# Double-buffering the per-chunk selection bits and loading them one chunk earlier

A Trainium2 kernel in raw Bass, reviewed for correctness before it was run.

## The reference

~~~python
import numpy as np
import jax
import jax.numpy as jnp
def _softmax(x, axis=-1):
    return jax.nn.softmax(x, axis=axis)
def _gelu(x):
    return jax.nn.gelu(x, approximate=True)
def _silu(x):
    return jax.nn.silu(x)
def _sigmoid(x):
    return jax.nn.sigmoid(x)
def _layernorm(x, axis=-1, eps=1e-05):
    m = jnp.mean(x, axis=axis, keepdims=True)
    v = jnp.var(x, axis=axis, keepdims=True)
    return (x - m) / jnp.sqrt(v + eps)
def _scatter_add(tgt, idx, src, axis=0):
    return tgt.at[idx].add(src)
def _segment_sum(src, seg, n):
    return jax.ops.segment_sum(src, seg, n)
kernel_name = 'mk_dlrm_tower_d1_rec_r8_124cbe'
def setup_inputs(seed: int=0):
    np.random.seed(seed)
    _w = jnp.asarray
    def _rec_inputs():
        import jax
        import jax.numpy as jnp
        _tk = jax.random.key(seed)
        dense_ctx = jax.random.normal(jax.random.fold_in(_tk, 190), (2048, 16), jnp.float32)
        ids = jnp.stack([jax.random.randint(jax.random.fold_in(_tk, 200 + f), (2048,), 0, v, jnp.int32) for f, v in enumerate([125000, 1000, 125000, 1000, 125000, 1000, 1000, 1000, 1250, 125000, 125000, 1250, 12500, 125000, 1000, 125000, 1250, 1000, 125000, 1250, 1000, 125000, 1000, 1250, 125000, 1250, 12500, 12500, 12500, 1000, 1250, 125000, 125000, 1000, 12500, 1250, 1000, 1250, 1000, 125000, 1000, 125000, 1250, 1250, 1000, 12500, 12500, 1250, 1000, 1250])], axis=1)
        tbl_0 = 0.05 * jax.random.normal(jax.random.fold_in(_tk, 500 + 0), (125000, 16), jnp.float32)
        tbl_1 = 0.05 * jax.random.normal(jax.random.fold_in(_tk, 500 + 1), (1000, 16), jnp.float32)
        tbl_2 = 0.05 * jax.random.normal(jax.random.fold_in(_tk, 500 + 2), (125000, 16), jnp.float32)
        tbl_3 = 0.05 * jax.random.normal(jax.random.fold_in(_tk, 500 + 3), (1000, 16), jnp.float32)
        tbl_4 = 0.05 * jax.random.normal(jax.random.fold_in(_tk, 500 + 4), (125000, 16), jnp.float32)
        tbl_5 = 0.05 * jax.random.normal(jax.random.fold_in(_tk, 500 + 5), (1000, 16), jnp.float32)
        tbl_6 = 0.05 * jax.random.normal(jax.random.fold_in(_tk, 500 + 6), (1000, 16), jnp.float32)
        tbl_7 = 0.05 * jax.random.normal(jax.random.fold_in(_tk, 500 + 7), (1000, 16), jnp.float32)
        tbl_8 = 0.05 * jax.random.normal(jax.random.fold_in(_tk, 500 + 8), (1250, 16), jnp.float32)
        tbl_9 = 0.05 * jax.random.normal(jax.random.fold_in(_tk, 500 + 9), (125000, 16), jnp.float32)
        tbl_10 = 0.05 * jax.random.normal(jax.random.fold_in(_tk, 500 + 10), (125000, 16), jnp.float32)
        tbl_11 = 0.05 * jax.random.normal(jax.random.fold_in(_tk, 500 + 11), (1250, 16), jnp.float32)
        tbl_12 = 0.05 * jax.random.normal(jax.random.fold_in(_tk, 500 + 12), (12500, 16), jnp.float32)
        tbl_13 = 0.05 * jax.random.normal(jax.random.fold_in(_tk, 500 + 13), (125000, 16), jnp.float32)
        tbl_14 = 0.05 * jax.random.normal(jax.random.fold_in(_tk, 500 + 14), (1000, 16), jnp.float32)
        tbl_15 = 0.05 * jax.random.normal(jax.random.fold_in(_tk, 500 + 15), (125000, 16), jnp.float32)
        tbl_16 = 0.05 * jax.random.normal(jax.random.fold_in(_tk, 500 + 16), (1250, 16), jnp.float32)
        tbl_17 = 0.05 * jax.random.normal(jax.random.fold_in(_tk, 500 + 17), (1000, 16), jnp.float32)
        tbl_18 = 0.05 * jax.random.normal(jax.random.fold_in(_tk, 500 + 18), (125000, 16), jnp.float32)
        tbl_19 = 0.05 * jax.random.normal(jax.random.fold_in(_tk, 500 + 19), (1250, 16), jnp.float32)
        tbl_20 = 0.05 * jax.random.normal(jax.random.fold_in(_tk, 500 + 20), (1000, 16), jnp.float32)
        tbl_21 = 0.05 * jax.random.normal(jax.random.fold_in(_tk, 500 + 21), (125000, 16), jnp.float32)
        tbl_22 = 0.05 * jax.random.normal(jax.random.fold_in(_tk, 500 + 22), (1000, 16), jnp.float32)
        tbl_23 = 0.05 * jax.random.normal(jax.random.fold_in(_tk, 500 + 23), (1250, 16), jnp.float32)
        tbl_24 = 0.05 * jax.random.normal(jax.random.fold_in(_tk, 500 + 24), (125000, 16), jnp.float32)
        tbl_25 = 0.05 * jax.random.normal(jax.random.fold_in(_tk, 500 + 25), (1250, 16), jnp.float32)
        tbl_26 = 0.05 * jax.random.normal(jax.random.fold_in(_tk, 500 + 26), (12500, 16), jnp.float32)
        tbl_27 = 0.05 * jax.random.normal(jax.random.fold_in(_tk, 500 + 27), (12500, 16), jnp.float32)
        tbl_28 = 0.05 * jax.random.normal(jax.random.fold_in(_tk, 500 + 28), (12500, 16), jnp.float32)
        tbl_29 = 0.05 * jax.random.normal(jax.random.fold_in(_tk, 500 + 29), (1000, 16), jnp.float32)
        tbl_30 = 0.05 * jax.random.normal(jax.random.fold_in(_tk, 500 + 30), (1250, 16), jnp.float32)
        tbl_31 = 0.05 * jax.random.normal(jax.random.fold_in(_tk, 500 + 31), (125000, 16), jnp.float32)
        tbl_32 = 0.05 * jax.random.normal(jax.random.fold_in(_tk, 500 + 32), (125000, 16), jnp.float32)
        tbl_33 = 0.05 * jax.random.normal(jax.random.fold_in(_tk, 500 + 33), (1000, 16), jnp.float32)
        tbl_34 = 0.05 * jax.random.normal(jax.random.fold_in(_tk, 500 + 34), (12500, 16), jnp.float32)
        tbl_35 = 0.05 * jax.random.normal(jax.random.fold_in(_tk, 500 + 35), (1250, 16), jnp.float32)
        tbl_36 = 0.05 * jax.random.normal(jax.random.fold_in(_tk, 500 + 36), (1000, 16), jnp.float32)
        tbl_37 = 0.05 * jax.random.normal(jax.random.fold_in(_tk, 500 + 37), (1250, 16), jnp.float32)
        tbl_38 = 0.05 * jax.random.normal(jax.random.fold_in(_tk, 500 + 38), (1000, 16), jnp.float32)
        tbl_39 = 0.05 * jax.random.normal(jax.random.fold_in(_tk, 500 + 39), (125000, 16), jnp.float32)
        tbl_40 = 0.05 * jax.random.normal(jax.random.fold_in(_tk, 500 + 40), (1000, 16), jnp.float32)
        tbl_41 = 0.05 * jax.random.normal(jax.random.fold_in(_tk, 500 + 41), (125000, 16), jnp.float32)
        tbl_42 = 0.05 * jax.random.normal(jax.random.fold_in(_tk, 500 + 42), (1250, 16), jnp.float32)
        tbl_43 = 0.05 * jax.random.normal(jax.random.fold_in(_tk, 500 + 43), (1250, 16), jnp.float32)
        tbl_44 = 0.05 * jax.random.normal(jax.random.fold_in(_tk, 500 + 44), (1000, 16), jnp.float32)
        tbl_45 = 0.05 * jax.random.normal(jax.random.fold_in(_tk, 500 + 45), (12500, 16), jnp.float32)
        tbl_46 = 0.05 * jax.random.normal(jax.random.fold_in(_tk, 500 + 46), (12500, 16), jnp.float32)
        tbl_47 = 0.05 * jax.random.normal(jax.random.fold_in(_tk, 500 + 47), (1250, 16), jnp.float32)
        tbl_48 = 0.05 * jax.random.normal(jax.random.fold_in(_tk, 500 + 48), (1000, 16), jnp.float32)
        tbl_49 = 0.05 * jax.random.normal(jax.random.fold_in(_tk, 500 + 49), (1250, 16), jnp.float32)
        _rk = jax.random.fold_in(_tk, 7)
        W_top1 = 0.0283866 * jax.random.normal(jax.random.fold_in(_tk, 801), (1241, 512), jnp.float32)
        W_top2 = 0.0441942 * jax.random.normal(jax.random.fold_in(_tk, 802), (512, 256), jnp.float32)
        W_top3 = 0.0625 * jax.random.normal(jax.random.fold_in(_tk, 803), (256, 1), jnp.float32)
        b_top1 = jnp.zeros((512,), jnp.float32)
        b_top2 = jnp.zeros((256,), jnp.float32)
        return (dense_ctx, ids, tbl_0, tbl_1, tbl_2, tbl_3, tbl_4, tbl_5, tbl_6, tbl_7, tbl_8, tbl_9, tbl_10, tbl_11, tbl_12, tbl_13, tbl_14, tbl_15, tbl_16, tbl_17, tbl_18, tbl_19, tbl_20, tbl_21, tbl_22, tbl_23, tbl_24, tbl_25, tbl_26, tbl_27, tbl_28, tbl_29, tbl_30, tbl_31, tbl_32, tbl_33, tbl_34, tbl_35, tbl_36, tbl_37, tbl_38, tbl_39, tbl_40, tbl_41, tbl_42, tbl_43, tbl_44, tbl_45, tbl_46, tbl_47, tbl_48, tbl_49, W_top1, b_top1, W_top2, b_top2, W_top3)
    dense_ctx, ids, tbl_0, tbl_1, tbl_2, tbl_3, tbl_4, tbl_5, tbl_6, tbl_7, tbl_8, tbl_9, tbl_10, tbl_11, tbl_12, tbl_13, tbl_14, tbl_15, tbl_16, tbl_17, tbl_18, tbl_19, tbl_20, tbl_21, tbl_22, tbl_23, tbl_24, tbl_25, tbl_26, tbl_27, tbl_28, tbl_29, tbl_30, tbl_31, tbl_32, tbl_33, tbl_34, tbl_35, tbl_36, tbl_37, tbl_38, tbl_39, tbl_40, tbl_41, tbl_42, tbl_43, tbl_44, tbl_45, tbl_46, tbl_47, tbl_48, tbl_49, W_top1, b_top1, W_top2, b_top2, W_top3 = _rec_inputs()
    def _L0_rec_setup():
        import jax, jax.numpy as jnp
        import numpy as np
        _NUM_FIELDS = 50
        _I_IDX, _J_IDX = np.triu_indices(_NUM_FIELDS, k=1)
        key = jax.random.key(seed)
        x = jax.random.normal(key, (2048, _NUM_FIELDS, 16), dtype=jnp.float32)
        return {'x': x}
    _L0_rec_all = _L0_rec_setup()
    _L0_rec_in = {k: v for k, v in _L0_rec_all.items() if k in ()}
    del _L0_rec_all
    return {'dense_ctx': dense_ctx, 'ids': ids, 'tbl_0': tbl_0, 'tbl_1': tbl_1, 'tbl_2': tbl_2, 'tbl_3': tbl_3, 'tbl_4': tbl_4, 'tbl_5': tbl_5, 'tbl_6': tbl_6, 'tbl_7': tbl_7, 'tbl_8': tbl_8, 'tbl_9': tbl_9, 'tbl_10': tbl_10, 'tbl_11': tbl_11, 'tbl_12': tbl_12, 'tbl_13': tbl_13, 'tbl_14': tbl_14, 'tbl_15': tbl_15, 'tbl_16': tbl_16, 'tbl_17': tbl_17, 'tbl_18': tbl_18, 'tbl_19': tbl_19, 'tbl_20': tbl_20, 'tbl_21': tbl_21, 'tbl_22': tbl_22, 'tbl_23': tbl_23, 'tbl_24': tbl_24, 'tbl_25': tbl_25, 'tbl_26': tbl_26, 'tbl_27': tbl_27, 'tbl_28': tbl_28, 'tbl_29': tbl_29, 'tbl_30': tbl_30, 'tbl_31': tbl_31, 'tbl_32': tbl_32, 'tbl_33': tbl_33, 'tbl_34': tbl_34, 'tbl_35': tbl_35, 'tbl_36': tbl_36, 'tbl_37': tbl_37, 'tbl_38': tbl_38, 'tbl_39': tbl_39, 'tbl_40': tbl_40, 'tbl_41': tbl_41, 'tbl_42': tbl_42, 'tbl_43': tbl_43, 'tbl_44': tbl_44, 'tbl_45': tbl_45, 'tbl_46': tbl_46, 'tbl_47': tbl_47, 'tbl_48': tbl_48, 'tbl_49': tbl_49, 'W_top1': W_top1, 'b_top1': b_top1, 'W_top2': W_top2, 'b_top2': b_top2, 'W_top3': W_top3}
def reference(dense_ctx, ids, tbl_0, tbl_1, tbl_2, tbl_3, tbl_4, tbl_5, tbl_6, tbl_7, tbl_8, tbl_9, tbl_10, tbl_11, tbl_12, tbl_13, tbl_14, tbl_15, tbl_16, tbl_17, tbl_18, tbl_19, tbl_20, tbl_21, tbl_22, tbl_23, tbl_24, tbl_25, tbl_26, tbl_27, tbl_28, tbl_29, tbl_30, tbl_31, tbl_32, tbl_33, tbl_34, tbl_35, tbl_36, tbl_37, tbl_38, tbl_39, tbl_40, tbl_41, tbl_42, tbl_43, tbl_44, tbl_45, tbl_46, tbl_47, tbl_48, tbl_49, W_top1, b_top1, W_top2, b_top2, W_top3):
    import jax
    import jax.numpy as jnp
    def _L0_rec_ref(x):
        import jax, jax.numpy as jnp
        import numpy as np
        _NUM_FIELDS = 50
        _I_IDX, _J_IDX = np.triu_indices(_NUM_FIELDS, k=1)
        gram = jnp.einsum('bid,bjd->bij', x, x)
        return gram[:, _I_IDX, _J_IDX]
    e = jnp.stack([tbl_0[ids[:, 0]], tbl_1[ids[:, 1]], tbl_2[ids[:, 2]], tbl_3[ids[:, 3]], tbl_4[ids[:, 4]], tbl_5[ids[:, 5]], tbl_6[ids[:, 6]], tbl_7[ids[:, 7]], tbl_8[ids[:, 8]], tbl_9[ids[:, 9]], tbl_10[ids[:, 10]], tbl_11[ids[:, 11]], tbl_12[ids[:, 12]], tbl_13[ids[:, 13]], tbl_14[ids[:, 14]], tbl_15[ids[:, 15]], tbl_16[ids[:, 16]], tbl_17[ids[:, 17]], tbl_18[ids[:, 18]], tbl_19[ids[:, 19]], tbl_20[ids[:, 20]], tbl_21[ids[:, 21]], tbl_22[ids[:, 22]], tbl_23[ids[:, 23]], tbl_24[ids[:, 24]], tbl_25[ids[:, 25]], tbl_26[ids[:, 26]], tbl_27[ids[:, 27]], tbl_28[ids[:, 28]], tbl_29[ids[:, 29]], tbl_30[ids[:, 30]], tbl_31[ids[:, 31]], tbl_32[ids[:, 32]], tbl_33[ids[:, 33]], tbl_34[ids[:, 34]], tbl_35[ids[:, 35]], tbl_36[ids[:, 36]], tbl_37[ids[:, 37]], tbl_38[ids[:, 38]], tbl_39[ids[:, 39]], tbl_40[ids[:, 40]], tbl_41[ids[:, 41]], tbl_42[ids[:, 42]], tbl_43[ids[:, 43]], tbl_44[ids[:, 44]], tbl_45[ids[:, 45]], tbl_46[ids[:, 46]], tbl_47[ids[:, 47]], tbl_48[ids[:, 48]], tbl_49[ids[:, 49]]], axis=1)
    z = _L0_rec_ref(e)
    z = z.reshape(z.shape[0], -1)
    h = jnp.concatenate([z, dense_ctx], axis=1)
    h = jnp.maximum(h @ W_top1 + b_top1, 0.0)
    h = jnp.maximum(h @ W_top2 + b_top2, 0.0)
    y = h @ W_top3
    return y
_drawn_inputs = setup_inputs
def setup_inputs(seed=0):
    import zlib
    import numpy as np
    out = dict(_drawn_inputs(seed))
    spreads = {'b_top1': (0.0, 0.1), 'b_top2': (0.0, 0.1)}
    factors = {'tbl_0': 5.28,
     'tbl_1': 5.064,
     'tbl_2': 4.573,
     'tbl_3': 4.888,
     'tbl_4': 4.547,
     'tbl_5': 5.155,
     'tbl_6': 4.591,
     'tbl_7': 4.628,
     'tbl_8': 4.946,
     'tbl_9': 4.733,
     'tbl_10': 4.869,
     'tbl_11': 4.682,
     'tbl_12': 4.651,
     'tbl_13': 4.652,
     'tbl_14': 4.907,
     'tbl_15': 4.546,
     'tbl_16': 5.106,
     'tbl_17': 4.425,
     'tbl_18': 5.122,
     'tbl_19': 5.033,
     'tbl_20': 4.705,
     'tbl_21': 4.83,
     'tbl_22': 4.947,
     'tbl_23': 5.099,
     'tbl_24': 4.853,
     'tbl_25': 4.969,
     'tbl_26': 4.868,
     'tbl_27': 5.177,
     'tbl_28': 4.673,
     'tbl_29': 5.063,
     'tbl_30': 5.446,
     'tbl_31': 5.581,
     'tbl_32': 5.003,
     'tbl_33': 4.868,
     'tbl_34': 5.439,
     'tbl_35': 4.65,
     'tbl_36': 4.569,
     'tbl_37': 4.85,
     'tbl_38': 4.752,
     'tbl_39': 4.706,
     'tbl_40': 4.711,
     'tbl_41': 4.776,
     'tbl_42': 4.966,
     'tbl_43': 4.809,
     'tbl_44': 4.942,
     'tbl_45': 4.851,
     'tbl_46': 4.626,
     'tbl_47': 4.145,
     'tbl_48': 4.981,
     'tbl_49': 4.876}
    for name, (base, spread) in spreads.items():
        noise = np.random.default_rng([zlib.crc32(name.encode()), seed]).standard_normal(out[name].shape)
        drawn = base * np.exp(spread * noise) if base else spread * noise
        out[name] = jnp.asarray(drawn.astype(out[name].dtype))
    for name, factor in factors.items():
        out[name] = (out[name] * factor).astype(out[name].dtype)
    return out
~~~

## The kernel before

This version passed the check below.

Parts that the change does not touch are left out, as marked.

~~~python
from contextlib import ExitStack
import numpy as np
import concourse.bass as bass
from concourse import mybir
F32 = mybir.dt.float32
F16 = mybir.dt.float16
I32 = mybir.dt.int32
U32 = mybir.dt.uint32
ALU = mybir.AluOpType
ACT = mybir.ActivationFunctionType
B = 2048
DIM = 16
NF = 50
ND = 16
TILE = 128
TPC = 4
CHUNK = TILE * TPC
NCH = B // CHUNK
NTILES = B // TILE
Q = 4
SPQ = TILE // Q
TWO = 2
STEP = 64
COLS = TILE // TWO
EVACS = 4
SLOTS = SPQ // TWO // EVACS
SCALE = 16.0
ROWS = [125000, 1000, 125000, 1000, 125000, 1000, 1000, 1000, 1250, 125000, 125000, 1250, 12500,
# ... lines 29 to 31 left out
SMALL_SIZES = (1000, 1250)
MED_SIZE = 12500
SMALL = [f for size in SMALL_SIZES for f in range(NF) if ROWS[f] == size]
NM = 4
MED = [f for f in range(NF) if ROWS[f] == MED_SIZE][:NM]
REST = [f for f in range(NF) if f not in SMALL and f not in MED]
BIG = MED + REST
NS, NB, NR = len(SMALL), len(BIG), len(REST)
GRP = 4
EVEN = NS - NS % GRP
FIELD = SMALL[:EVEN] + MED + SMALL[EVEN:] + REST
TP = 125
KS = [ROWS[f] // TP for f in SMALL]
KOFF = [sum(KS[:j]) for j in range(NS)]
KSUM = sum(KS)
KMAX = max(KS)
KM = MED_SIZE // TP
PR = 2
PRM = 4
MGRP = 2
NG = -(-NS // GRP)
NGM = NM // MGRP
TABLES = [range(q * GRP, min(NS, (q + 1) * GRP)) for q in range(NG)] + \
         [range(q * MGRP, (q + 1) * MGRP) for q in range(NGM)]
SLICES = [KS[q * GRP] // PR for q in range(NG)] + [KM // PRM] * NGM
SOFF = [sum(SLICES[:q]) for q in range(NG + NGM + 1)]
RING = 5
IDS_BUFS = 4
LOOKS = 3
PICK_LAG = 6
assert all(KS[j] == PR * SLICES[j // GRP] for j in range(NS)) and len(MED) == NM
WSCALE = 64.0
ZSCALE = 16.0
JJ = NF // 2
JS = EVEN // 2
JM = NM // 2
JL = JS + JM + 1
WORDS = 2 * DIM
PICK_BITS = NS + 2 * NM
MED_HALF = MED_SIZE // PRM // 2
ST = 11
TOP = 5
PIECES = []
# ... lines 75 to 79 left out
TOP_P = _p
for _g in range(5):
    PIECES.append((ST * _g + 1, TOP, ST * _g, TOP, TOP_P + TOP * (_g // 2), TOP * (_g % 2)))
DENSE_P = TOP_P + 3 * TOP
DENSE_R = 2
DENSE_K = ND // DENSE_R
KP = DENSE_P + DENSE_R
NCOL = NF - 1
HID1, HID2 = 512, 256
N1, N2 = HID1 // 128, HID2 // 128
PLOADS = 4
PB = [sum(KS[:min(NS, i * GRP * NG // PLOADS)]) for i in range(PLOADS + 1)]
def groups_of(n):
    return range(NG if n == 0 else NG + NGM)
def slices_in(n):
    return SOFF[len(groups_of(n))]
FIRST_SLICE = [sum(slices_in(m) for m in range(n)) for n in range(NCH + 1)]
FIRST_GROUP = [sum(len(groups_of(m)) for m in range(n)) for n in range(NCH + 1)]
ORDER = [(n, q) for n in range(NCH) for q in groups_of(n)]
MORE = slices_in(1)
SLOT_AT = [-(-MORE * t // TPC) for t in range(TPC + 1)]
GROUP_POS = 8
EARLY = 14
MIDDLE = 18
def slice_of(s):
    q = next(q for q in range(NG + NGM) if s < SOFF[q + 1])
    return q, s - SOFF[q]
def slices_at(t, g):
    lo, hi = SLOT_AT[t], SLOT_AT[t + 1]
    return range(lo + (hi - lo) * g // GROUP_POS, lo + (hi - lo) * (g + 1) // GROUP_POS)
def end_of(o):
    n, q = ORDER[o]
    return FIRST_SLICE[n] + SOFF[q + 1]
def half_slot_of_end(o):
    n, q = ORDER[o]
    if n == 0:
        return 0
    at = SOFF[q + 1] - 1
    t = next(t for t in range(TPC) if at < SLOT_AT[t + 1])
    late = 2 * (at - SLOT_AT[t]) >= SLOT_AT[t + 1] - SLOT_AT[t]
    return 2 * ((n - 1) * TPC + t) + late
LOADS_FIRST = FIRST_GROUP[1] + IDS_BUFS
LOADS_AT = [[o for o in range(LOADS_FIRST, len(ORDER)) if half_slot_of_end(o - IDS_BUFS) == h]
            for h in range(2 * NTILES)]
IDS_COLS = NCH * NS * CHUNK // 128
IDSM_ROWS = (NCH - 1) * NM
IDSM_COLS = IDSM_ROWS * CHUNK // 128
PIECE_INC = 16 * TWO * len(PIECES)
FEED = 5
TURN_STEP, L2_STEP = 5, 7
L1_MM = ST * 3
ONE_K = ST - 1
LAG = 3
AHEAD = 8
PACE = 3
def fields_gathered(T):
    return range(0 if T < TPC else NM, NB)
def rows_gathered(T):
    return 16 * (NB + (T // TPC) * NR)
def build(nc, small, med, big, ids_small, ids_med, ids_sample, ids_big, dense, w1, w2, b2, w3, y):
    ctx = ExitStack()
    with ctx:
        def sb(name, shape, dt):
            return ctx.enter_context(nc.sbuf_tensor(name, shape, dt))
        def sem(name):
            return ctx.enter_context(nc.semaphore(name))
        ids16_dram = nc.dram_tensor("ids16_dram", (NCH * NS, CHUNK), F16).ap()
        ids16m_dram = nc.dram_tensor("ids16m_dram", (IDSM_ROWS, CHUNK), F16).ap()
        parts = sb("parts", [128, KSUM, 2, DIM], F16)
        parts_med = sb("parts_med", [128, NM, KM * 2 * DIM], F16)
        w1_sb = sb("w1_sb", [128, ST, 2, HID1], F16)
        w2_sb = sb("w2_sb", [128, N1, HID2], F32)
        w3_sb = sb("w3_sb", [128, HID2], F32)
        b2_sb = sb("b2_sb", [128, HID2], F32)
        identity = sb("identity", [128, 128], F32)
        rows = sb("rows", [128, len(SMALL_SIZES), KMAX // PR], F32)
        rows_med = sb("rows_med", [128, KM // PRM], F32)
        odd = sb("odd", [128, TPC, PICK_BITS], I32)
        ids_bc = sb("ids_bc", [128, IDS_BUFS, GRP, CHUNK], F16)
        onehot = sb("onehot", [128, RING, GRP, CHUNK], F16)
        looked = sb("looked", [128, LOOKS, 2 * TPC * 2 * PR * WORDS], F16)
        gidx = sb("gidx", [128, NTILES, NB], I32)
        emb = sb("emb", [128, TPC, NB, DIM], F32)
        known = sb("known", [128, 2, TPC, JL, 2, DIM, 2], F16)
        fresh = sb("fresh", [128, TPC, JJ - JL, 2, DIM, 2], F16)
        turned = sb("turned", [128, 2, SPQ, STEP], F16)
        turned2 = sb("turned2", [128, 2, SPQ, NF], F16)
        gram = sb("gram", [128, 2, NCOL * COLS], F32)
        z_both = sb("z_both", [128, 2, 2 * ST * TILE], F32)
        z = z_both[:, 0, :].rearrange("p (i a k b) -> p i a k b", i=2, a=TWO, b=COLS)
        z_parts = z_both[:, 1, :].bitcast(F16).rearrange("p (i s k b) -> p i s k b", i=2, s=2, b=TILE)
        h1 = sb("h1", [128, HID1], F32)
        h1_turned = sb("h1_turned", [128, N1, TILE], F32)
        h2 = sb("h2", [128, HID2], F32)
        offsets = h2[:, 0:128]
        y_sb = sb("y_sb", [128, NTILES], F32)
        stage = gram[:, :, :].rearrange("p a n -> p (a n)")
        w1_f32 = z_both[:, :, :].rearrange("p a n -> p (a n)").rearrange("p (k n) -> p k n", n=HID1)
        small_f32 = stage[:, 0:KSUM * DIM].rearrange("p (k d) -> p k d", d=DIM)
        def staged(after, cols):
            return (stage[:, after:after + cols].bitcast(I32), stage[:, after + cols:after + 2 * cols].bitcast(I32),
                    stage[:, after + 2 * cols:after + 2 * cols + cols // 2].bitcast(F16))
        ids_i32, pair_i32, ids16 = staged(KSUM * DIM, IDS_COLS)
        idm_i32, quad_i32, idm16 = staged(KSUM * DIM + IDS_COLS * 5 // 2, IDSM_COLS)
        med_f32 = (parts_med[:, 1, :].bitcast(F32), gram[:, 0, 0:KM * DIM],
                   parts_med[:, 3, :].bitcast(F32), gram[:, 1, 0:KM * DIM])
        MED_HOME = (0, 2, 1, 3)
        def looked_small(o):
            return looked[:, o % LOOKS, :].rearrange("p (h t a i w) -> p h t a i w", h=2, t=TPC, a=2, i=PR)
        def looked_med(o):
            return looked[:, o % LOOKS, :].rearrange("p (a t i w) -> p a t i w", a=MGRP, t=TPC, i=PRM)
        def med_parts(m):
            return parts_med[:, m, :].rearrange("p (k s d) -> p k s d", s=2, d=DIM)
        gram_ps = ctx.enter_context(nc.psum_tensor("gram_ps", [128, Q, 512], F32))
        look_ps = ctx.enter_context(nc.psum_tensor("look_ps", [128, 2, 512], F32))
        start_banks = (look_ps, gram_ps[:, 0:2, :])
        hid_ps = ctx.enter_context(nc.psum_tensor("hid_ps", [128, HID1], F32))
        mid_ps = ctx.enter_context(nc.psum_tensor("mid_ps", [128, N1, TILE], F32))
        out_ps = mid_ps[:, 0:N2, :].rearrange("p n b -> p (n b)")
        ids_in = sem("ids_in")
        sample_in = sem("sample_in")
        small_in = [sem(f"small_in{i}") for i in range(PLOADS)]
        med_in = [sem(f"med_in{i}") for i in range(NM)]
        pairs_made = sem("pairs_made")
        ids_cast = sem("ids_cast")
# ... lines 205 to 221 left out
        picks_begun = sem("picks_begun")
        picked = sem("picked")
        moved = sem("moved")
        dve_step = sem("dve_step")
# ... lines 226 to 241 left out
        scored = sem("scored")
        y_out = sem("y_out")
        def piece_of(piece, T, a):
            r0, nr, c0, ncol, p0, k0 = piece
            return (z[p0:p0 + nr, T % 2, a, k0:k0 + ncol, :].rearrange("p k b -> p (k b)"),
                    gram[a * STEP + r0:a * STEP + r0 + nr, T % 2, c0 * COLS:(c0 + ncol) * COLS])
        def products(T):
            return z[0:KP, T % 2, :, :, :].rearrange("p a k b -> p k a b")
        def halves(T, x):
            return z_parts[0:KP, T % 2, x, :, :].rearrange("p k (a b) -> p k a b", a=TWO)
        def evacuation(T, e, a):
            at = slice(a * STEP, a * STEP + NF)
            n = COLS // EVACS
            src = gram_ps[at, :, 0:SLOTS * TWO * NF].rearrange("p k (b a j) -> p a j k b", a=TWO, j=NF)
            out = gram[at, T % 2, :].rearrange("p (j b) -> p j b", b=COLS)[:, :, e * n:(e + 1) * n]\
                .rearrange("p j (k b) -> p j k b", k=Q)
            return out, src[:, a, 0:NCOL]
        block = ctx.enter_context(nc.Block())
        @block.sync
        def _(sp):
            def load_ids_bc(o):
                n, q = ORDER[o]
                cnt = len(TABLES[q])
                if q < NG:
                    src = ids16_dram[n * NS + TABLES[q][0]:n * NS + TABLES[q][0] + cnt, :]
                else:
                    first = (n - 1) * NM + TABLES[q][0]
                    src = ids16m_dram[first:first + cnt, :]
                if o >= IDS_BUFS:
                    sp.wait_ge(onehot_ready, end_of(o - IDS_BUFS))
                sp.dma_start(ids_bc[:, o % IDS_BUFS, 0:cnt, :], src.unsqueeze(0).broadcast_to([128, cnt, CHUNK]))\
                  .then_inc(ids_bc_in[o % IDS_BUFS], 16)
            def load_sample_ids(n):
                if n > 0:
                    sp.wait_ge(picked, FIRST_GROUP[n])
                sp.dma_start(odd[:, :, :], ids_sample[n, :, :, :]).then_inc(sample_in, 16)
            def pack(T, sides=range(TWO)):
                if T >= 2:
                    sp.wait_ge(z_split, T - 1)
                sp.sem_inc(packs_begun, 1)
                sp.wait_ge(gram_copied, TWO * EVACS * (T + 1))
                for a in sides:
                    for piece in PIECES:
                        out, src = piece_of(piece, T, a)
                        sp.dma_start(out, src).then_inc(packed[T % 2], 16)
                sp.dma_start(z[DENSE_P:KP, T % 2, :, 0:DENSE_K, :].rearrange("p a k b -> p a (k b)"),
                             dense[:, T, :, :]).then_inc(dense_in[T % 2], 16)
            sp.dma_start(ids_i32, ids_small).then_inc(ids_in, 16)
            sp.dma_start(idm_i32, ids_med).then_inc(ids_in, 16)
            sp.dma_start(small_f32[:, 0:PB[1], :], small[:, 0:PB[1], :]).then_inc(small_in[0], 16)
            sp.wait_ge(ids_cast, 1)
            sp.dma_start(ids16_dram.rearrange("r s -> (r s)").rearrange("(p n) -> p n", p=128), ids16).then_inc(ids_saved, 16)
            sp.wait_ge(ids_saved, 16)
            for q in range(IDS_BUFS):
                load_ids_bc(q)
                if q + 1 < PLOADS:
                    sp.dma_start(small_f32[:, PB[q + 1]:PB[q + 2], :], small[:, PB[q + 1]:PB[q + 2], :])\
                      .then_inc(small_in[q + 1], 16)
            load_sample_ids(0)
            for s, d in ((w1_f32, w1), (w2_sb[:, :, :], w2), (b2_sb[:, :], b2.broadcast_to([128, HID2])),
                         (w3_sb[:, :], w3.broadcast_to([128, HID2]))):
                sp.dma_start(s, d).then_inc(weights_in, 16)
            for o in range(IDS_BUFS, FIRST_GROUP[1]):
                load_ids_bc(o)
            sp.wait_ge(ids_cast, 2)
            sp.dma_start(ids16m_dram.rearrange("r s -> (r s)").rearrange("(p n) -> p n", p=128), idm16).then_inc(ids_saved, 16)
            for m in (0, 2):
                sp.dma_start(med_f32[m], med[:, MED_HOME[m], :]).then_inc(med_in[m], 16)
            for o in range(FIRST_GROUP[1], LOADS_FIRST):
                load_ids_bc(o)
            sp.wait_ge(ids_saved, 32)
            sp.wait_ge(parts_ready, PLOADS)
            for m in (1, 3):
                sp.dma_start(med_f32[m], med[:, MED_HOME[m], :]).then_inc(med_in[m], 16)
            for T in range(NTILES):
                if T % TPC == 0 and T // TPC + 1 < NCH:
                    load_sample_ids(T // TPC + 1)
                for h in range(2):
                    for o in LOADS_AT[2 * T + h]:
                        load_ids_bc(o)
                if T == 1:
                    sp.wait_ge(w1_ready, 1)
                if T >= 1:
                    pack(T - 1)
            pack(NTILES - 1, (0,))
            for first, end in ((0, NTILES - 1), (NTILES - 1, NTILES)):
                sp.wait_ge(scored, end)
                out = y[first * TILE:end * TILE].rearrange("(p t) -> p t", p=TILE)
                sp.dma_start(out, y_sb[:, first:end]).then_inc(y_out, 16)
            sp.wait_ge(y_out, 32)
        @block.gpsimd
        def _(pool):
            def pace(T, f):
                fields = fields_gathered(T)
                if T < LAG:
                    i = T * NB + f
                    if i > AHEAD and f % PACE == 0:
                        pool.wait_ge(onehot_used, i - AHEAD)
                    return
                for e in range(EVACS):
                    if f == fields[e * len(fields) // EVACS] and EVACS * (T - LAG) + e > 0:
                        pool.wait_ge(gram_done, EVACS * (T - LAG) + e)
            def gathers(T):
                if T >= TPC:
                    pool.wait_ge(emb_read, T + 1 - TPC)
                for f in fields_gathered(T):
                    pace(T, f)
                    pool.indirect_dma_start(
                        emb[:, T % TPC, f, :], None, big[f],
                        bass.IndirectOffsetOnAxis(ap=gidx[:, T, f:f + 1], axis=0)).then_inc(gathered[T % TPC], 16)
            for s in range(len(SMALL_SIZES)):
# ... lines 353 to 359 left out
            pool.wait_ge(gidx_first, 16)
            gathers(0)
            pool.wait_ge(gidx_rest, 16)
            for T in range(1, NTILES):
                gathers(T)
        @block.vector
        def _(dve):
            def compare(n, q, k):
                o = FIRST_GROUP[n] + q
                s = FIRST_SLICE[n] + SOFF[q] + k
                if k == 0:
                    dve.wait_ge(ids_bc_in[o % IDS_BUFS], 16 * (o // IDS_BUFS + 1))
                if s >= RING:
                    dve.wait_ge(onehot_used, s - RING + 1)
                cnt = len(TABLES[q])
                if q < NG:
                    row = rows[0:TP, SMALL_SIZES.index(ROWS[SMALL[q * GRP]]), k:k + 1]
                else:
                    row = rows_med[0:TP, k:k + 1]
                nc.vector.tensor_scalar(onehot[0:TP, s % RING, 0:cnt, :], ids_bc[0:TP, o % IDS_BUFS, 0:cnt, :],
                                        row, None, ALU.is_equal).then_inc(onehot_ready, 1)
            def pick(n, q):
                o = FIRST_GROUP[n] + q
                if q == 0:
                    dve.wait_ge(odd_made, n + 1)
                dve.wait_ge(looked_ready, o + 1)
                cnt = len(TABLES[q])
                dve.sem_inc(picks_begun, 1)
                if q < NG:
                    for h in range(-(-cnt // 2)):
                        na = min(2, cnt - 2 * h)
                        both = looked_small(o)[:, h, :, 0:na, :, :].bitcast(U32)
                        first = TABLES[q][0] + 2 * h
                        mask = odd[:, :, first:first + na].unsqueeze(3)\
                            .broadcast_to([128, TPC, na, WORDS // 2])
                        last = nc.vector.copy_predicated(both[:, :, :, 0, :], mask, both[:, :, :, 1, :])
                    last.then_inc(picked, 1)
                else:
                    four = looked_med(o).bitcast(U32)
                    first = NS + TABLES[q][0]
                    def bit(at, width):
                        return odd[:, :, at:at + MGRP].rearrange("p t a -> p a t").unsqueeze(3)\
                            .broadcast_to([128, MGRP, TPC, width])
                    nc.vector.copy_predicated(four[:, :, :, 0:2, :].rearrange("p a t i w -> p a t (i w)"),
                                              bit(first + NM, WORDS),
                                              four[:, :, :, 2:4, :].rearrange("p a t i w -> p a t (i w)"))\
                        .then_inc(narrowed, 1)
                    dve.wait_ge(narrowed, (n - 1) * NGM + q - NG + 1)
                    nc.vector.copy_predicated(four[:, :, :, 0, :], bit(first, WORDS // 2), four[:, :, :, 1, :])\
                        .then_inc(picked, 1)
            def find_odd(n):
                dve.wait_ge(sample_in, n * 16 + 16)
                nc.vector.tensor_scalar(odd[:, :, 0:NS + NM], odd[:, :, 0:NS + NM], 1, None, ALU.bitwise_and)
                nc.vector.tensor_scalar(odd[:, :, NS + NM:], odd[:, :, NS + NM:], 2, None, ALU.bitwise_and)\
                    .then_inc(odd_made, 1)
            def compare_and_pick(n, s):
                if s == RING:
                    find_odd(n)
                compare(n, *slice_of(s))
                for q in groups_of(n):
                    if s == SOFF[q + 1] + PICK_LAG:
                        pick(n, q)
            def last_picks(n):
                for q in groups_of(n):
                    if SOFF[q + 1] + PICK_LAG >= slices_in(n):
                        pick(n, q)
            def split_products(T):
                dve.wait_ge(z_hi, T + 1)
                for a in range(TWO):
                    last = nc.vector.scalar_tensor_tensor(halves(T, 1)[:, :, a, :], products(T)[:, :, a, :], ZSCALE,
                                                          halves(T, 0)[:, :, a, :], ALU.mult, ALU.subtract)
                last.then_inc(z_split, 1)
            def homes(T):
                t, half = T % TPC, T // TPC % 2
                runs = [(emb[:, t, NM, :], known[:, half, t, JL - 1, :, :, 1])]
                runs += [(emb[:, t, NM + 1 + a:NB:2, :], fresh[:, t, :, :, :, a]) for a in range(2)]
                if T < TPC:
                    runs += [(emb[:, t, a:NM:2, :], known[:, half, t, JS:JS + JM, :, :, a]) for a in range(2)]
                return runs
            def part(home, x):
                return home[:, x, :] if len(home.shape) == 3 else home[:, :, x, :]
            def split_rows(T):
                dve.wait_ge(gathered[T % TPC], rows_gathered(T))
                if T // TPC >= 2 and T % TPC == 0:
                    dve.wait_ge(turned_ready, 4 * TPC * (T // TPC - 1))
                for e, home in homes(T):
                    last = nc.vector.tensor_scalar(part(home, 0), e, SCALE, None, ALU.mult)
                last.then_inc(dve_step, 1)
                dve.wait_ge(dve_step, T + 1)
                for e, home in homes(T):
                    last = nc.vector.scalar_tensor_tensor(part(home, 1), e, SCALE, part(home, 0), ALU.mult, ALU.subtract)
                last.then_inc(emb_read, 1)
            def turn(T):
                dve.wait_ge(emb_read, T + 1)
                if T % TPC == 0:
                    dve.wait_ge(moved, FIRST_GROUP[T // TPC + 1])
                if T >= 2:
                    dve.wait_ge(gram_done, EVACS * (T - 1))
                for src, j0, j1 in ((known[:, T // TPC % 2, T % TPC], 0, JL), (fresh[:, T % TPC], JL, JJ)):
                    words = src.rearrange("p j s d a -> p j s (d a)").bitcast(U32)
                    for buf, way in ((turned, 1), (turned2, -1)):
                        out = buf[:, T % 2, :, 2 * j0:2 * j1].bitcast(U32).rearrange("p b j -> p j b")
                        nc.vector.transpose(out, words[:, :, ::way, :]).then_inc(turned_ready, 1)
            def copy_dots(T, e):
                if e == 0:
                    dve.wait_ge(packed[T % 2], PIECE_INC * (T // 2))
                dve.wait_ge(gram_done, EVACS * T + e + 1)
                out, src = evacuation(T, e, 1)
                nc.vector.tensor_scalar(out, src, 1.0 / (SCALE * SCALE), None, ALU.mult).then_inc(gram_copied, 1)
            def med_low(i):
                dve.wait_ge(med_hi, i + 1)
                home = med_parts(MED_HOME[i])
                nc.vector.scalar_tensor_tensor(home[0:TP, :, 1, :],
                                               med_f32[i][0:TP, :].rearrange("p (k d) -> p k d", d=DIM), SCALE,
                                               home[0:TP, :, 0, :], ALU.mult, ALU.subtract).then_inc(med_lo, 1)
# ... lines 475 to 491 left out
            def score(T):
                dve.wait_ge(mlp_done, 3 * T + 3)
                nc.vector.tensor_tensor(h2[:, :], out_ps, b2_sb[:, :], ALU.add).then_inc(biased, 1)
                dve.wait_ge(biased, T + 1)
                nc.vector.scalar_tensor_tensor(h2[:, :], h2[:, :], 0.0, w3_sb[:, :], ALU.max, ALU.mult,
                                               accum_out=y_sb[:, T:T + 1]).then_inc(scored, 1)
            nc.vector.memset(turned[:, :, :, NF:], 0.0)
            dve.wait_ge(offsets_made, 1)
            nc.vector.tensor_scalar(identity[:, :], offsets[:, :], 0.0, None, ALU.is_equal).then_inc(identity_made, 1)
            dve.wait_ge(ids_in, 32)
            nc.vector.tensor_scalar(pair_i32, ids_i32, 1, None, ALU.logical_shift_right)
            nc.vector.tensor_scalar(quad_i32, idm_i32, 2, None, ALU.logical_shift_right).then_inc(pairs_made, 1)
            dve.wait_ge(pairs_made, 1)
            nc.vector.tensor_copy(ids16, pair_i32).then_inc(ids_cast, 1)
            nc.vector.tensor_scalar(idm16, quad_i32, -float(MED_HALF), None, ALU.add).then_inc(ids_cast, 1)
            dve.wait_ge(rows_made, 1)
            for s in range(slices_in(0)):
                i = SOFF.index(s) * PLOADS // NG if s in SOFF and SOFF.index(s) * PLOADS % NG == 0 else None
                if i is not None:
                    dve.wait_ge(hi_made, i + 1)
                    piece = slice(PB[i], PB[i + 1])
                    nc.vector.scalar_tensor_tensor(parts[0:TP, piece, 1, :], small_f32[0:TP, piece, :], SCALE,
                                                   parts[0:TP, piece, 0, :], ALU.mult, ALU.subtract)\
                        .then_inc(parts_ready, 1)
                compare_and_pick(0, s)
            last_picks(0)
            for i in range(NM):
                med_low(i)
            for T in range((NCH - 1) * TPC):
                slot(T)
                if T == 0:
                    dve.wait_ge(w1_hi, NG // 2)
                    nc.vector.scalar_tensor_tensor(w1_sb[0:KP, :, 1, :], w1_f32[0:KP], WSCALE, w1_sb[0:KP, :, 0, :],
                                                   ALU.mult, ALU.subtract).then_inc(w1_lo, 1)
                    dve.wait_ge(w1_lo, 1)
                    for a in range(TWO):
                        nc.vector.memset(z[96:128, :, a, TOP:ONE_K, :], 0.0)
                        last = nc.vector.memset(z[96:128, :, a, ONE_K, :], 1.0)
                    last.then_inc(w1_ready, 1)
            first = (NCH - 1) * TPC
            score(first - 4)
            for T in range(first, NTILES):
                split_products(T - 2)
                if T > first:
                    score(T - 3)
                split_rows(T)
                turn(T)
                if T == first:
                    score(T - 3)
                for e in range(EVACS):
# ... lines 542 to 548 left out
        def _(pe):
            def look_up(n, s, banks=(look_ps,)):
                q, k = slice_of(s)
                o = FIRST_GROUP[n] + q
                at_ring = (FIRST_SLICE[n] + s) % RING
                if k == 0 and o >= len(banks):
                    pe.wait_ge(looked_ready, o + 1 - len(banks))
                pe.wait_ge(onehot_ready, FIRST_SLICE[n] + s + 1)
                bank = banks[o % len(banks)]
                for i, j in enumerate(TABLES[q]):
# ... lines 559 to 566 left out
                    for t in range(TPC):
                        at = (t * 2 + side) * width if q < NG else t * width
                        last = nc.tensor.matmul(
                            bank[:, half, at:at + width], onehot[0:TP, at_ring, i, t * TILE:(t + 1) * TILE],
                            moving.rearrange("p i s d -> p (i s d)"), start=(k == 0 and side == 0 and t == 0),
                            stop=(k == SLICES[q] - 1), skip_group_check=True)
                last.then_inc(onehot_used, 1)
# ... lines 574 to 588 left out
            def first_layer(T, i):
                k, (w, x) = i // 3, ((0, 0), (1, 0), (0, 1))[i % 3]
                return nc.tensor.matmul(hid_ps[:, :], z_parts[0:KP, T % 2, x, k, :], w1_sb[0:KP, k, w, :],
                                        start=(i == 0), stop=(i == L1_MM - 1))
            def mlp(T, g):
# ... lines 594 to 617 left out
            def slot(T):
                for g in range(GROUP_POS):
                    if T >= 1 and g % 2 == 0:
                        dots(T - 1, g // 2)
                    if T >= 3:
                        mlp(T - 3, g)
                    if T < (NCH - 1) * TPC:
                        for s in slices_at(T % TPC, g):
                            if s == SOFF[NG] and T < TPC:
                                pe.wait_ge(med_lo, NM)
                            look_up(T // TPC + 1, s)
            for s in range(slices_in(0)):
                if s in SOFF:
                    pe.wait_ge(parts_ready, SOFF.index(s) * PLOADS // NG + 1)
                look_up(0, s, banks=start_banks)
            for T in range((NCH - 1) * TPC + 1):
                if T == TPC - 1:
                    pe.wait_ge(weights_in, 16 * 4)
                    pe.wait_ge(w1_ready, 1)
                slot(T)
            first = (NCH - 1) * TPC
            for g in range(L2_STEP):
                mlp(first - 2, g)
            for T in range(first, NTILES):
                for e in range(EVACS):
                    dots(T, e)
# ... lines 644 to 651 left out
        def _(act):
            def copy_dots(T, e):
                if e == 0 and T >= 2:
                    act.wait_ge(packed[T % 2], PIECE_INC * (T // 2))
                if e == 0 and T < 2:
                    act.wait_ge(med_lo, NM)
                act.wait_ge(gram_done, EVACS * T + e + 1)
                for a in range(TWO if T < (NCH - 1) * TPC else 1):
                    out, src = evacuation(T, e, a)
                    nc.scalar.activation(out, src, ACT.Copy, scale=1.0 / (SCALE * SCALE)).then_inc(gram_copied, 1)
            def copy_lookups(n, q, banks=(look_ps,)):
                o = FIRST_GROUP[n] + q
                if o >= LOOKS:
                    act.wait_ge(moved, o - LOOKS + 1)
# ... lines 666 to 677 left out
            def move(n, q):
                act.wait_ge(picked, FIRST_GROUP[n] + q + 1)
                if q == 0 and n > 1:
                    act.wait_ge(turned_ready, 4 * TPC * (n - 1))
                o, to = FIRST_GROUP[n] + q, known[:, n % 2]
                if q >= NG:
                    last = nc.scalar.activation(
                        to[:, :, JS + q - NG, :, :, :].rearrange("p t s d a -> p t (s d) a"),
                        looked_med(o)[:, :, :, 0, :].rearrange("p a t w -> p t w a"), ACT.Copy)
                else:
                    cnt = len(TABLES[q])
                    for h in range(-(-cnt // 2)):
                        j = TABLES[q][0] // 2 + h
                        j = j if j < JS else j + JM
                        na = min(2, cnt - 2 * h)
                        last = nc.scalar.activation(
                            to[:, :, j, :, :, 0:na].rearrange("p t s d a -> p t (s d) a"),
                            looked_small(o)[:, h, :, 0:na, 0, :].rearrange("p t a w -> p t w a"), ACT.Copy)
                last.then_inc(moved, 1)
            def split_products(T):
# ... lines 698 to 717 left out
            def slot(T):
                n = T // TPC + 1
                for g in range(GROUP_POS):
                    if g % 2 == 1 and T >= 1:
                        copy_dots(T - 1, g // 2)
                    if T >= 3:
                        copy_mlp(T - 3, g)
                    if g == 0 and T >= TPC and T % TPC == 0:
                        for q in groups_of(n - 1)[-2:]:
                            move(n - 1, q)
                    if n < NCH:
                        for s in slices_at(T % TPC, g):
                            q, k = slice_of(s)
                            if k == SLICES[q] - 1:
                                copy_lookups(n, q)
                                if q >= 2:
                                    move(n, q - 2)
                    if g == 4 and T >= 2:
                        split_products(T - 2)
            act.dma_start(gidx[:, 0, :], ids_big[:, 0, :]).then_inc(gidx_first, 16)
# ... lines 738 to 754 left out
            for q in (NG - 2, NG - 1):
                move(0, q)
            for i in range(NM):
                med_high(i)
            act.wait_ge(ids_saved, 32)
            for T in range((NCH - 1) * TPC + 1):
                slot(T)
            first = (NCH - 1) * TPC
            for g in range(L2_STEP):
                copy_mlp(first - 2, g)
            for T in range(first, NTILES):
                for e in range(EVACS):
                    copy_dots(T, e)
# ... lines 768 to 779 left out
def pair_rows():
    zero = NF * (NF - 1) // 2 + ND
    at = np.full((KP, ST), zero)
    seen = 0
    for r0, nr, c0, ncol, p0, k0 in PIECES:
        for r in range(nr):
            for k in range(ncol):
                if c0 + k < r0 + r:
                    i, j = sorted((FIELD[c0 + k], FIELD[r0 + r]))
                    at[p0 + r, k0 + k] = i * (2 * NF - i - 1) // 2 + j - i - 1
                    seen += 1
    assert seen == NF * (NF - 1) // 2
    for d in range(ND):
        at[DENSE_P + d // DENSE_K, d % DENSE_K] = NF * (NF - 1) // 2 + d
    assert at[KP - 1, ONE_K] == zero
    at[KP - 1, ONE_K] = zero + 1
    return at
def kernel(**inputs):
    import concourse.bacc as bacc
# ... lines 799 to 803 left out
    med = np.stack([a[f"tbl_{f}"].reshape(TP, KM * DIM) for f in MED], axis=1)
    med = np.concatenate([med, np.zeros((128 - TP, NM, KM * DIM), np.float32)])
    at = pair_rows()
    at = np.concatenate([at, np.full((128 - KP, ST), NF * (NF - 1) // 2 + ND)])
    w1 = np.concatenate([a["W_top1"], np.zeros((1, HID1), np.float32), a["b_top1"].reshape(1, HID1)])[at]
    dense = a["dense_ctx"].reshape(NTILES, Q, EVACS, SLOTS, TWO, DENSE_R, DENSE_K).transpose(5, 0, 4, 6, 2, 1, 3)\
        .reshape(DENSE_R, NTILES, TWO, DENSE_K * COLS)
    by_chunk = ids[:, SMALL].reshape(NCH, CHUNK, NS).transpose(0, 2, 1).reshape(NCH * NS, CHUNK)
    by_chunk_med = ids[:, MED].reshape(NCH, CHUNK, NM).transpose(0, 2, 1)[1:]
    bits = ids[:, SMALL + MED + MED]
    arrays = {
# ... lines 815 to 817 left out
        "ids_small": by_chunk.reshape(128, IDS_COLS),
        "ids_sample": bits.reshape(NCH, TPC, TILE, PICK_BITS).transpose(0, 2, 1, 3),
        "ids_big": ids[:, BIG].reshape(NTILES, TILE, NB).transpose(1, 0, 2),
        "dense": dense,
# ... lines 822 to 830 left out
    ap = {k: nc.dram_tensor(k, v.shape, mybir.dt.from_np(v.dtype), kind="ExternalInput").ap()
          for k, v in arrays.items()}
    y = nc.dram_tensor("y", (B,), F32, kind="ExternalOutput").ap()
# ... lines 834 to 840 left out
~~~

## The change

The selection bits that choose between the candidate rows of a looked-up table get two buffers, indexed by `n % 2`, in place of one. Chunk 1's bits are loaded during start-up, and each later chunk's bits are loaded at the second tile of the chunk two before it. The sync engine therefore no longer waits for all of the previous chunk's picks, and `find_odd` finds its data already on chip. A buffer is overwritten only once the picks of the chunk two back are finished.

~~~diff
--- before.py
+++ after.py
@@ -153,9 +153,9 @@
         b2_sb = sb("b2_sb", [128, HID2], F32)
         identity = sb("identity", [128, 128], F32)
         rows = sb("rows", [128, len(SMALL_SIZES), KMAX // PR], F32)
         rows_med = sb("rows_med", [128, KM // PRM], F32)
-        odd = sb("odd", [128, TPC, PICK_BITS], I32)
+        odd = sb("odd", [128, 2, TPC, PICK_BITS], I32)
         ids_bc = sb("ids_bc", [128, IDS_BUFS, GRP, CHUNK], F16)
         onehot = sb("onehot", [128, RING, GRP, CHUNK], F16)
         looked = sb("looked", [128, LOOKS, 2 * TPC * 2 * PR * WORDS], F16)
         gidx = sb("gidx", [128, NTILES, NB], I32)
@@ -271,11 +271,11 @@
                     sp.wait_ge(onehot_ready, end_of(o - IDS_BUFS))
                 sp.dma_start(ids_bc[:, o % IDS_BUFS, 0:cnt, :], src.unsqueeze(0).broadcast_to([128, cnt, CHUNK]))\
                   .then_inc(ids_bc_in[o % IDS_BUFS], 16)
             def load_sample_ids(n):
-                if n > 0:
-                    sp.wait_ge(picked, FIRST_GROUP[n])
-                sp.dma_start(odd[:, :, :], ids_sample[n, :, :, :]).then_inc(sample_in, 16)
+                if n >= 2:
+                    sp.wait_ge(picked, FIRST_GROUP[n - 1])
+                sp.dma_start(odd[:, n % 2, :, :], ids_sample[n, :, :, :]).then_inc(sample_in, 16)
             def pack(T, sides=range(TWO)):
                 if T >= 2:
                     sp.wait_ge(z_split, T - 1)
                 sp.sem_inc(packs_begun, 1)
@@ -300,8 +300,9 @@
             load_sample_ids(0)
             for s, d in ((w1_f32, w1), (w2_sb[:, :, :], w2), (b2_sb[:, :], b2.broadcast_to([128, HID2])),
                          (w3_sb[:, :], w3.broadcast_to([128, HID2]))):
                 sp.dma_start(s, d).then_inc(weights_in, 16)
+            load_sample_ids(1)
             for o in range(IDS_BUFS, FIRST_GROUP[1]):
                 load_ids_bc(o)
             sp.wait_ge(ids_cast, 2)
             sp.dma_start(ids16m_dram.rearrange("r s -> (r s)").rearrange("(p n) -> p n", p=128), idm16).then_inc(ids_saved, 16)
@@ -313,10 +314,10 @@
             sp.wait_ge(parts_ready, PLOADS)
             for m in (1, 3):
                 sp.dma_start(med_f32[m], med[:, MED_HOME[m], :]).then_inc(med_in[m], 16)
             for T in range(NTILES):
-                if T % TPC == 0 and T // TPC + 1 < NCH:
-                    load_sample_ids(T // TPC + 1)
+                if T % TPC == 1 and T // TPC + 2 < NCH:
+                    load_sample_ids(T // TPC + 2)
                 for h in range(2):
                     for o in LOADS_AT[2 * T + h]:
                         load_ids_bc(o)
                 if T == 1:
@@ -389,17 +390,17 @@
                     for h in range(-(-cnt // 2)):
                         na = min(2, cnt - 2 * h)
                         both = looked_small(o)[:, h, :, 0:na, :, :].bitcast(U32)
                         first = TABLES[q][0] + 2 * h
-                        mask = odd[:, :, first:first + na].unsqueeze(3)\
+                        mask = odd[:, n % 2, :, first:first + na].unsqueeze(3)\
                             .broadcast_to([128, TPC, na, WORDS // 2])
                         last = nc.vector.copy_predicated(both[:, :, :, 0, :], mask, both[:, :, :, 1, :])
                     last.then_inc(picked, 1)
                 else:
                     four = looked_med(o).bitcast(U32)
                     first = NS + TABLES[q][0]
                     def bit(at, width):
-                        return odd[:, :, at:at + MGRP].rearrange("p t a -> p a t").unsqueeze(3)\
+                        return odd[:, n % 2, :, at:at + MGRP].rearrange("p t a -> p a t").unsqueeze(3)\
                             .broadcast_to([128, MGRP, TPC, width])
                     nc.vector.copy_predicated(four[:, :, :, 0:2, :].rearrange("p a t i w -> p a t (i w)"),
                                               bit(first + NM, WORDS),
                                               four[:, :, :, 2:4, :].rearrange("p a t i w -> p a t (i w)"))\
@@ -408,10 +409,10 @@
                     nc.vector.copy_predicated(four[:, :, :, 0, :], bit(first, WORDS // 2), four[:, :, :, 1, :])\
                         .then_inc(picked, 1)
             def find_odd(n):
                 dve.wait_ge(sample_in, n * 16 + 16)
-                nc.vector.tensor_scalar(odd[:, :, 0:NS + NM], odd[:, :, 0:NS + NM], 1, None, ALU.bitwise_and)
-                nc.vector.tensor_scalar(odd[:, :, NS + NM:], odd[:, :, NS + NM:], 2, None, ALU.bitwise_and)\
+                nc.vector.tensor_scalar(odd[:, n % 2, :, 0:NS + NM], odd[:, n % 2, :, 0:NS + NM], 1, None, ALU.bitwise_and)
+                nc.vector.tensor_scalar(odd[:, n % 2, :, NS + NM:], odd[:, n % 2, :, NS + NM:], 2, None, ALU.bitwise_and)\
                     .then_inc(odd_made, 1)
             def compare_and_pick(n, s):
                 if s == RING:
                     find_odd(n)
~~~

## The check

The check is the build for the chip, then a run in the instruction-level simulator with its race detector on. The run must end, and the outputs must be finite and agree with the reference within bounds. The ways it can end:

A. it passes
B. a data race: two accesses to the same memory (SBUF, PSUM or DRAM) that nothing orders, a PSUM bank conflict among them
C. a semaphore race: a wait that different increments can meet, or an increment or clear that is not ordered with a wait and can change what the wait sees
D. deadlock or hang: instructions wait on each other for ever, whether the build finds the cycle, the simulator stops, or the run times out
E. NaN or inf turns up in an output or on the way
F. wrong values: finite, but they differ from the reference by more than the check allows
G. a read of memory that was never written or still holds another tile's data, or an access out of bounds
H. the build refuses the kernel: no space, an operand or instruction that the hardware rules do not allow, or a check of the builder such as low-precision accumulation
I. the chip stops the program with an error

## The review, before the run

**Derived numbers.** There are 29 small fields (16 of 1000 rows, 13 of 1250), so NG = 8 groups with 4,4,4,4,5,5,5,5 slices. The two medium groups have 25 slices each. Chunk 0 has 8 groups and 36 slices; later chunks have 10 groups and 86 slices. FIRST_GROUP is 0, 8, 18, 28, 38.

**Data hazards on `odd`.**
- Load 2 rewrites half 0 after `sp.wait_ge(picked, FIRST_GROUP[n - 1])`, which is `picked >= 8`, so every chunk 0 pick is done.
- Load 3 rewrites half 1 after `picked >= 18`, so every chunk 1 pick is done.
- Loads 0 and 1 go to different halves and need no wait for space.
- Picks read after `dve.wait_ge(odd_made, n + 1)`, and they use the same `n % 2` as `find_odd` and the load. No index is stale.

**The semaphore `sample_in`.** All four loads raise it by 16, and `find_odd(n)` waits for `n * 16 + 16`. This is the place that deserves the least trust.

Before the change, load n+1 followed a wait on the picks of chunk n. Those picks come after `find_odd(n)`, so each threshold could be met by only one set of increments.

Now `load_sample_ids(0)` is followed by four weight `dma_start` calls and then `load_sample_ids(1)`. No wait stands between them, and load 1 has none of its own because `if n >= 2` skips it. The DVE reaches `find_odd(0)` only at `s == RING`, its sixth slice. Nothing orders that wait with load 1's issue.

`dve.wait_ge(sample_in, 16)` can therefore be met by load 0, by load 1, or by a mix of their engine completions. The Trainium skill's DMA page describes this: with two DMAs in flight on one semaphore, the later one's early completions can fill the earlier one's count, and one queue does not make completions FIFO. `find_odd(0)` could then mask half 0 before load 0 has landed.

The rest of the kernel avoids this shape. `small_in[i]`, `med_in[i]` and `ids_bc_in[o % IDS_BUFS]` are separate semaphores. `ids_in` and `weights_in` are shared, but their visible waits are for the full total. `ids_saved` has a wait of 16 before its second DMA.

**Later loads on `sample_in`.**
- Load 2 is issued at T = 1. At T = 0 the loads in `LOADS_AT[1]` wait for `onehot_ready` up to slice 21 of chunk 1. `find_odd(1)` comes before compare 5 of that chunk, so its wait for 32 is already met.
- Load 3 at T = 5 is ordered in the same way after `find_odd(2)`, through `LOADS_AT[9]`.
- Only the pair 0 and 1 is unordered. The wait for 32 needs both loads complete and is sound.

**Progress.** Load 2's wait for `picked >= 8` depends only on chunk 0, which finishes before the tile slots. Load 3's `picked >= 18` was formerly demanded at T = 4, so asking for it at T = 5 is weaker. All four loads are issued once: 0 and 1 at start-up, 2 at T = 1, 3 at T = 5. No cycle found.

**Space.** `odd` grows from 592 to 1184 bytes per partition. The listed tensors total about 211,200 bytes, against roughly 208 KiB (212,992 bytes) usable. It fits.

**Shapes and dtypes.** `odd[:, n % 2, :, first:first + na]` is still [128, TPC, na] with the same inner strides. The medium mask and the bitwise operations keep their shapes. Each half is fully loaded before use if the counts mean what they should. PSUM, the matmuls and the numerics are untouched.

**Simulated values.** Load 0 is issued first and would normally land first, so the numbers would probably come out right. The race detector should object to the ambiguous wait regardless. It might instead report the unordered access to half 0, which would be a data race.

Chances: A 12%, B 8%, C 75%, D 1%, E 0.5%, F 1%, G 1%, H 1%, I 0.5%.
Forecast: C

## The result

The version failed with a semaphore race.

~~~text
SemaphoreRace: DVE (I-1473) waits for semaphore $101 sample_in >= 16, which can be met by SP (I-65) (incremented it to 16) and also by SP (I-70) (incremented it to 32): on hardware the wait may pass after either.
~~~

## The repair

A later version passed the same check. Against the failing version:

~~~diff
--- before.py
+++ after.py
@@ -191,19 +191,19 @@
         def med_parts(m):
             return parts_med[:, m, :].rearrange("p (k s d) -> p k s d", s=2, d=DIM)
         gram_ps = ctx.enter_context(nc.psum_tensor("gram_ps", [128, Q, 512], F32))
         look_ps = ctx.enter_context(nc.psum_tensor("look_ps", [128, 2, 512], F32))
         start_banks = (look_ps, gram_ps[:, 0:2, :])
         hid_ps = ctx.enter_context(nc.psum_tensor("hid_ps", [128, HID1], F32))
         mid_ps = ctx.enter_context(nc.psum_tensor("mid_ps", [128, N1, TILE], F32))
         out_ps = mid_ps[:, 0:N2, :].rearrange("p n b -> p (n b)")
         ids_in = sem("ids_in")
-        sample_in = sem("sample_in")
+        sample_in = [sem(f"sample_in{i}") for i in range(2)]
         small_in = [sem(f"small_in{i}") for i in range(PLOADS)]
         med_in = [sem(f"med_in{i}") for i in range(NM)]
         pairs_made = sem("pairs_made")
         ids_cast = sem("ids_cast")
         ids_saved = sem("ids_saved")
         odd_made = sem("odd_made")
         weights_in = sem("weights_in")
         rows_made = sem("rows_made")
         hi_made = sem("hi_made")
@@ -268,19 +268,19 @@
                     first = (n - 1) * NM + TABLES[q][0]
                     src = ids16m_dram[first:first + cnt, :]
                 if o >= IDS_BUFS:
                     sp.wait_ge(onehot_ready, end_of(o - IDS_BUFS))
                 sp.dma_start(ids_bc[:, o % IDS_BUFS, 0:cnt, :], src.unsqueeze(0).broadcast_to([128, cnt, CHUNK]))\
                   .then_inc(ids_bc_in[o % IDS_BUFS], 16)
             def load_sample_ids(n):
                 if n >= 2:
                     sp.wait_ge(picked, FIRST_GROUP[n - 1])
-                sp.dma_start(odd[:, n % 2, :, :], ids_sample[n, :, :, :]).then_inc(sample_in, 16)
+                sp.dma_start(odd[:, n % 2, :, :], ids_sample[n, :, :, :]).then_inc(sample_in[n % 2], 16)
             def pack(T, sides=range(TWO)):
                 if T >= 2:
                     sp.wait_ge(z_split, T - 1)
                 sp.sem_inc(packs_begun, 1)
                 sp.wait_ge(gram_copied, TWO * EVACS * (T + 1))
                 for a in sides:
                     for piece in PIECES:
                         out, src = piece_of(piece, T, a)
                         sp.dma_start(out, src).then_inc(packed[T % 2], 16)
@@ -403,19 +403,19 @@
                             .broadcast_to([128, MGRP, TPC, width])
                     nc.vector.copy_predicated(four[:, :, :, 0:2, :].rearrange("p a t i w -> p a t (i w)"),
                                               bit(first + NM, WORDS),
                                               four[:, :, :, 2:4, :].rearrange("p a t i w -> p a t (i w)"))\
                         .then_inc(narrowed, 1)
                     dve.wait_ge(narrowed, (n - 1) * NGM + q - NG + 1)
                     nc.vector.copy_predicated(four[:, :, :, 0, :], bit(first, WORDS // 2), four[:, :, :, 1, :])\
                         .then_inc(picked, 1)
             def find_odd(n):
-                dve.wait_ge(sample_in, n * 16 + 16)
+                dve.wait_ge(sample_in[n % 2], 16 * (n // 2 + 1))
                 nc.vector.tensor_scalar(odd[:, n % 2, :, 0:NS + NM], odd[:, n % 2, :, 0:NS + NM], 1, None, ALU.bitwise_and)
                 nc.vector.tensor_scalar(odd[:, n % 2, :, NS + NM:], odd[:, n % 2, :, NS + NM:], 2, None, ALU.bitwise_and)\
                     .then_inc(odd_made, 1)
             def compare_and_pick(n, s):
                 if s == RING:
                     find_odd(n)
                 compare(n, *slice_of(s))
                 for q in groups_of(n):
                     if s == SOFF[q + 1] + PICK_LAG:
~~~

## Why

**The fault.** The change moves chunk 1's load of selection bits into start-up, but both loads still count on one semaphore. `load_sample_ids(0)` is followed by the loop of four weight loads, then by the new `load_sample_ids(1)`. No wait stands between the two calls. Inside the function the only wait is now under `if n >= 2:`, so loads 0 and 1 carry none. Each ends in `.then_inc(sample_in, 16)`.

**How the message arises.** `find_odd(n)` waits with `dve.wait_ge(sample_in, n * 16 + 16)`. Only n = 0 gives a threshold of 16, so the reported wait is the one in `find_odd(0)`, reached at `s == RING`, the sixth slice of chunk 0. The sync engine's instructions I-65 and I-70 are five apart. That matches load 0, the four weight `dma_start` calls, and load 1. The tool says the increment "to 16" and the one "to 32" can each meet the wait. Nothing makes load 1's issue wait for the Vector engine to pass it.

**Why the kernel before passed.** There, load 1 ran `sp.wait_ge(picked, FIRST_GROUP[n])` with n = 1, which is `picked >= 8`. All of chunk 0's picks follow `odd_made`, which `find_odd(0)` raises. So load 1 could not add to the count until the wait for 16 had passed.

The two buffers in `odd` removed the need for that wait as a guard on memory. Its second duty, ordering the counter, went with it.

**The repair.** `sample_in` becomes a list of two. The load raises `sample_in[n % 2]`, and `find_odd` waits for `16 * (n // 2 + 1)` on the same entry. The thresholds for n = 0 to 3 are 16, 16, 32, 32. All three edited lines are needed, and the printed repair holds nothing else.

Each semaphore now has two loads with an explicit order:
- Entry 0 serves loads 0 and 2. Load 2 waits for `picked >= 8`, which comes after `find_odd(0)`.
- Entry 1 serves loads 1 and 3. Load 3 waits for `picked >= 18`, which comes after chunk 1's picks, hence after `find_odd(1)`.

This cures the fault rather than silencing the check. Load 1 can no longer contribute to the count that load 0's reader waits on, and the early load is kept.

It also simplifies the later loads. In the failing version, load 2's wait on `picked` alone did not order it after `find_odd(1)`; that order came indirectly from the waits in `load_ids_bc`. With one semaphore per half it no longer matters.

The indexing of `odd` by `n % 2`, the `picked` thresholds and the new issue points at T = 1 and T = 5 are unchanged by the repair and played no part beyond allowing the overlap.

**Not settled.** The message names one pair only, so it does not show whether the checker would have reported another later. It does not show that any value came out wrong. Moving load 1 back to T = 0 with its old wait should also remove this message, at the cost of the early load; not run. Restoring that wait at the load's start-up position would hang: `picked >= 8` needs the `load_ids_bc` calls for groups 4 to 7, which the sync engine issues after it.

## On a chip

It could do harm. The Trainium skill's page "DMA: Bandwidth & Descriptors" says that with two DMAs in flight on one semaphore, the later one's early engine completions can fill the count while the earlier is still landing, and reports stale data from this on trn2. Here `find_odd(0)` could mask half 0 before load 0 had fully landed, leaving unmasked ids as selection masks; how often the timing would allow that is not shown.

## The review in hindsight

The review was right, in letter and in cause. The deciding step was to ask what the removed wait on `picked` had ordered besides the buffer. It then listed the sync engine's instructions between the two loads and found "No wait stands between them, and load 1 has none of its own because `if n >= 2` skips it." It named the wait for 16 in `find_odd(0)` and the pair of loads that the tool later reported.

It was also useful that it cleared the other pairs one by one. It showed that loads 2 and 3 come after the earlier waits have passed, and that the wait for 32 needs both start-up loads complete. The comparison with `small_in[i]`, `med_in[i]` and `ids_bc_in[o % IDS_BUFS]` pointed at the form the repair took.

The remark that the checker might report the access to half 0 as a data race instead was left open as a smaller chance. It did not come about as the first failure.

## What to carry to other kernels

When a buffer is doubled so that a load can start earlier, check the semaphore that counts the loads as well as the buffer. A wait removed because the memory no longer needs it may also have kept two DMAs from being in flight on one counter. Give each in-flight buffer its own semaphore and derive its threshold from the number of uses of that buffer. Then check that each later load on that semaphore waits for something that follows the reader's wait on the load before.
